# A change to a kernel

A Trainium2 kernel in raw Bass. Each change is traced through the code before it is run; then its result is given, and at the end why.

## The inputs

From the reference program:

~~~python
kernel_name = 'mk_hybrid_d2_jaxref_r8_ac4a48'
~~~

The reference program's inputs, by name, type and shape:

~~~text
L0_attn_a_x: float32 [1, 2048, 128]
L0_attn_a_Wk: float32 [128, 128]
L0_attn_a_Wq: float32 [128, 128]
L0_attn_a_Wv: float32 [128, 128]
L0_attn_a_Wu: float32 [128, 128]
L0_attn_a_bu: float32 [128]
L0_attn_b_norm_g: float32 [128]
L0_attn_b_norm_b: float32 [128]
L0_attn_b_in_proj_w: float32 [512, 128]
L0_attn_b_conv_w: float32 [256, 4]
L0_attn_b_conv_b: float32 [256]
L0_attn_b_x_proj_w: float32 [40, 256]
L0_attn_b_dt_proj_w: float32 [256, 8]
L0_attn_b_dt_proj_b: float32 [256]
L0_attn_b_log_A: float32 [256, 16]
L0_attn_b_Dp: float32 [256]
L0_attn_b_out_proj_w: float32 [128, 256]
L0_ffn_w12: float32 [8, 512, 128]
L0_ffn_w3: float32 [8, 128, 256]
L0_ffn_gate_w: float32 [8, 128]
L1_attn_a_Wq: float32 [128, 128]
L1_attn_a_Wk: float32 [128, 128]
L1_attn_a_Wv: float32 [128, 128]
L1_attn_a_Wo: float32 [128, 128]
L1_attn_a_bo: float32 [128]
L1_attn_b_W_in: float32 [384, 128]
L1_attn_b_W_out: float32 [128, 128]
L1_attn_b_W_g1: float32 [128, 128]
L1_attn_b_W_g2: float32 [128, 128]
L1_attn_b_ln_w: float32 [128]
L1_ffn_gate_w: float32 [16, 128]
L1_ffn_e_bias: float32 [16]
L1_ffn_gate_proj: float32 [16, 64, 128]
L1_ffn_up_proj: float32 [16, 64, 128]
L1_ffn_down_proj: float32 [16, 128, 64]
L1_ffn_shared_gate_w: float32 [64, 128]
L1_ffn_shared_up_w: float32 [64, 128]
L1_ffn_shared_down_w: float32 [128, 64]
~~~

## The kernel

This version passes the check below. Parts that the changes do not touch are left out, as marked.

~~~python
from contextlib import ExitStack
import numpy as np
import concourse.bass as bass
from concourse import mybir
ALU = mybir.AluOpType
ACT = mybir.ActivationFunctionType
F32 = mybir.dt.float32
BF16 = mybir.dt.bfloat16
F32R = mybir.dt.float32r
U32 = mybir.dt.uint32
AX_X = mybir.AxisListType.X
P = 128
T = 2048
NT = T // P
CH = 512
NC_ = T // CH
TPC = CH // P
EPS = 1e-5
HEADS = 16
HD = P // HEADS
E0, H0, TOP0 = 8, 256, 2
DI, DS, DCONV, DTR = 256, 16, 4, 8
# ... lines 23 to 29 left out
        self.sem, self.n = sem, 0
    def mark(self, ins):
        self.n += 1
        ins.then_inc(self.sem, 1)
    def wait(self, eng):
        eng.wait_ge(self.sem, self.n)
# ... lines 36 to 38 left out
class Core:
# ... lines 40 to 45 left out
    def sem(self, name):
        self.stage_sems.append(self.nc.alloc_semaphore(name=name))
        return self.stage_sems[-1]
    def sb(self, name, shape, dt=F32):
        return self.ctx.enter_context(self.nc.sbuf_tensor(name, shape, dt))
# ... lines 51 to 54 left out
def tile_of(a, t):
    return a[:, t * P:(t + 1) * P]
# ... lines 57 to 59 left out
        self.core = core
# ... lines 61 to 75 left out
        cols = slice(c * CH, (c + 1) * CH)
        self.core.nc.vector.tensor_tensor(self.x_low[:, cols], self.core.xnT[:, cols],
                                          self.x_high[:, cols].bitcast(F32), ALU.subtract).then_inc(self.x_cut, 1)
    def matmul(self, bank, u, cols, chunk):
        nc = self.core.nc
        nc.tensor.matmul(bank, self.w_high[:, u, cols], self.x_high[:, chunk], start=True, stop=False)
        nc.tensor.matmul(bank, self.w_low[:, u, cols], self.x_high[:, chunk], start=False, stop=False)
        return nc.tensor.matmul(bank, self.w_high[:, u, cols], self.x_low[:, chunk], start=False, stop=True)
class ChunkNorm:
    def __init__(self, core, name, banks, early=0, early_bank=None, gain=None, shift=None):
        self.core, self.src, self.out, self.outT = core, core.x, core.xn, core.xnT
# ... lines 87 to 89 left out
        def sb(n, shape):
            return core.sb(f"{name}_{n}", shape)
# ... lines 92 to 98 left out
        sem, name = self.core.sem, self.name
# ... lines 100 to 109 left out
    def stat_rows(self, dve, c):
        nc, line = self.core.nc, self.core.dve_line
        tiles = range(c * TPC, (c + 1) * TPC)
        for t in tiles:
            line.mark(nc.vector.bn_stats(self.stats[:, t, :], self.src[:, t, :]))
        line.wait(dve)
        for t in tiles:
            line.mark(nc.vector.bn_aggr(self.mv[:, t, :], self.stats[:, t, :]))
        line.wait(dve)
        part = slice(c * TPC, (c + 1) * TPC)
        nc.vector.tensor_scalar(self.veps[:, part], self.mv[:, part, 1], EPS, None, ALU.add).then_inc(self.var_ready, 1)
# ... lines 121 to 134 left out
        nc, core = self.core.nc, self.core
# ... lines 136 to 144 left out
        cols = slice(c * CH, (c + 1) * CH)
# ... lines 146 to 153 left out
        cols = slice(c * CH, (c + 1) * CH)
# ... lines 155 to 157 left out
class MergedNorm(ChunkNorm):
# ... lines 159 to 163 left out
    def stat_rows(self, dve, c):
        nc, line = self.core.nc, self.core.dve_line
        part = slice(c * TPC, (c + 1) * TPC)
        for t in range(c * TPC, (c + 1) * TPC):
            line.mark(nc.vector.bn_stats(self.stats[:, t, :], self.src[:, t, :]))
        line.wait(dve)
        for t in range(c * TPC, (c + 1) * TPC):
            line.mark(nc.vector.bn_aggr(self.mv[:, t, :], self.stats[:, t, :]))
        line.wait(dve)
        nc.vector.tensor_scalar(self.var[:, 0, part], self.mv[:, part, 1], EPS, None, ALU.add).then_inc(self.var_ready, 1)
        nc.vector.tensor_scalar(self.var[:, 1, part], self.mv[:, part, 1], 1.0 + EPS, EPS * EPS, ALU.mult,
                                ALU.add).then_inc(self.var_ready, 1)
# ... lines 176 to 189 left out
def softmax_attention(core, ln, following):
    nc, w = core.nc, core.w
    SCALE = float(HD) ** -0.5
    NPART, KROWS = 3, 6 * HD
    HALF = P // 2
    ROWS = HALF + KROWS + NPART
    QPARTS = ((0, 3), (0, 2), (0, 1))
    KTIMES = (3, 2, 1)
    RING = 4
# ... lines 199 to 208 stand in the diff
        xn, xnT = core.xn, core.xnT
        idle = sb("idle", [P, CH], BF16)
        K_BANK, Q_BANK, V_BANK = (0, 1, 2, 3), (6, 4, 5, 6), (4, 5, 6, 4)
        v_all = sb("v_all", [P, NT, P])
        v_head = [sb(f"v_head{i}", [P, NT, VROWS]) for i in range(NBUF)]
        qst = [sb(f"q_stack{i}", [P, T], BF16) for i in range(NBUF)]
        kst = [sb(f"k_stack{i}", [P, T], BF16) for i in range(NBUF)]
        ones = sb("ones", [NPART, T], BF16)
        probs = sb("probs", [P, RING, T])
        mx = sb("row_max", [P, NT, 2])
        neg_max = sb("neg_max", [P, 32])
        nmT = sb("neg_maxT", [P, 32])
        nm_rest = sb("neg_max_rest", [P, 32])
# ... lines 222 to 236 stand in the diff
        k_first = core.sem("a_k_first")
        q_first = core.sem("a_q_first")
# ... lines 239 to 250 left out
        first_high = core.sem("a_first_high")
# ... lines 252 to 255 left out
        stacked = [core.sem(f"a_stacked{i}") for i in range(NBUF)]
        p1_done = core.sem("a_pass1_scores")
        max_done = core.sem("a_max_done")
        nm_found = core.sem("a_nm_found")
        nm_turned = core.sem("a_nm_turned")
        nm_line = core.sem("a_nm_line")
        nm_ready = core.sem("a_nm_ready")
        m_stored = core.sem("a_max_stored")
        m_loaded = [core.sem(f"a_max_loaded{i}") for i in range(NBUF)]
        v_staged = core.sem("a_v_staged")
        s_done = core.sem("a_scores")
        exp_done = core.sem("a_exp")
        pv_done = core.sem("a_pv")
# ... lines 269 to 275 stand in the diff
        late_placed = core.sem("a_late_placed")
# ... lines 277 to 282 stand in the diff
        STACK = 2 * 16 * (len(QPARTS) + len(KTIMES))
        FIRST = 16 * sum(KTIMES)
        EARLY = ("Wk0", "Wq0", "Wv0", "bu", "Wu0")
        @block.sync
        def _(sp):
# ... lines 288 to 313 left out
            def load_stack(head, par):
                for low in (0, HALF):
                    row = low
                    for first, n in QPARTS:
                        sp.dma_start(qst[par][row:row + n * HD, :],
                                     qd[head, first:first + n].rearrange("p s t -> (p s) t")).then_inc(stacked[par], 16)
                        row += n * HD
                    row = low
                    for part, n in enumerate(KTIMES):
# ... lines 323 to 373 stand in the diff
            ln.root(pool, 0)
            for name, sign in (("Wk0", -1), ("Wq0", 1)):
                core.loaded(pool, name)
# ... lines 377 to 384 left out
            for c in range(1, NC_):
# ... lines 386 to 390 left out
                nc.gpsimd.tensor_tensor(parts[:, 0, 2, cols], whole[0][:, cols], parts[:, 0, 1, cols],
                                        ALU.subtract).then_inc(q_third, 1)
            pool.wait_ge(v_copied, NC_)
            pool.wait_ge(ones_set, NBUF + 2)
            def stage_v(head, par):
                nc.gpsimd.tensor_copy(v_head[par][:, :, 0:HD], v_all[:, :, bass.ds(head * HD, HD)]).then_inc(v_staged, 1)
# ... lines 397 to 433 stand in the diff
        def _(pe):
            def find_k(c):
# ... lines 436 to 464 left out
            find_q(1)
            find_q(2)
# ... lines 467 to 542 stand in the diff
                cols = slice(c * CH, (c + 1) * CH)
                act.wait_ge(k_found, c + 1)
                nc.scalar.copy(parts[:, 1, 0, cols], core.ps[:, K_BANK[c], :]).then_inc(k_first, 1)
            def second_k(c):
                cols = slice(c * CH, (c + 1) * CH)
                act.wait_ge(k_rest, c + 1)
                nc.scalar.copy(parts[:, 1, 1, cols], whole[1][:, cols]).then_inc(k_second, 1)
# ... lines 550 to 581 left out
            second_q(3)
            for g in range(NC_):
# ... lines 584 to 613 stand in the diff
            nc.vector.memset(core.ps[:, O_BANK, :], 0.0).then_inc(core.o_zeroed, 1)
            line.after(dve, nc.vector.memset(neg_max[:], 0.0))
            def rest_k(c):
                cols = slice(c * CH, (c + 1) * CH)
                dve.wait_ge(k_first, c + 1)
                nc.vector.tensor_tensor(whole[1][:, cols], core.ps[:, K_BANK[c], :], parts[:, 1, 0, cols],
                                        ALU.subtract).then_inc(k_rest, 1)
# ... lines 621 to 646 left out
            nc.vector.tensor_tensor(parts[:, 0, 2, cols], whole[0][:, cols], parts[:, 0, 1, cols],
                                    ALU.subtract).then_inc(q0_third, 1)
            rest_k(2)
            third_k(1)
# ... lines 651 to 692 stand in the diff
    ne = scores.shape[-1]
    kth = top8[:, :, k - 1:k].to_broadcast([P, NT, ne])
    line.mark(nc.vector.tensor_tensor(work["gt"][:], scores, kth, ALU.is_gt))
    line.after(dve, nc.vector.tensor_tensor(work["eq"][:], scores, kth, ALU.is_equal))
    line.mark(nc.vector.tensor_tensor_scan(out=work["nth"][:].rearrange("p t e -> p (t e)"),
# ... lines 698 to 706 left out
def experts_top2(core, tag, ln, following):
    nc, w = core.nc, core.w
    NH = H0 // P
    LAST = NC_ * E0
    UP, DOWN, SCORES, SCRATCH = 0, 4, 6, 7
    with ExitStack() as ctx:
        def sb(name, shape, dt=F32):
            return ctx.enter_context(nc.sbuf_tensor(f"{tag}_{name}", shape, dt))
# ... lines 715 to 717 left out
        scores = sb("scores", [P, TPC, E0])
# ... lines 719 to 723 left out
        probs = sb("probs", [P, NT, E0])
# ... lines 725 to 745 left out
        def _(pe):
            def score(c):
                pe.wait_ge(ln.T_ready, c + 1)
                if c:
                    pe.wait_ge(scores_taken, c)
                for k in range(TPC):
                    last = nc.tensor.matmul(core.ps[:, SCORES, k * E0:(k + 1) * E0], tile_of(xnT, c * TPC + k),
                                            w["gate0"][:], start=True, stop=True)
                last.then_inc(scored, 1)
# ... lines 755 to 917 left out
def selective_scan(core, ln, following):
# ... lines 919 to 921 left out
    with ExitStack() as ctx:
        def sb(name, shape, dt=F32):
            return ctx.enter_context(nc.sbuf_tensor(f"s_{name}", shape, dt))
# ... lines 925 to 932 left out
        ones = sb("ones", [1, CH])
        xs = [[sb(f"xs{i}{d}", [P, CH]) for d in range(ND)] for i in range(2)]
# ... lines 935 to 946 left out
        RING = 4
# ... lines 948 to 989 left out
        out_done = core.sem("s_out")
        x_added = core.sem("s_x_added")
        UNITS = DS * ND
        A_BANKS, C_BANK, Y_BANK, T_BANKS = (0, 1), 2, 4, (4, 5)
        CONV_BANKS, DT_BANKS, Z_BANKS, XP_BANK, O_BANK = (6, 3), (6, 3), (3, 7), 7, 6
# ... lines 995 to 1124 left out
            def project_out(c):
                pe.wait_ge(y_done, ND * (c + 1))
                pe.wait_ge(delta_done, min(ND * (c + 1) + 1, ND * NC_))
                for k in range(TPC):
                    for d in range(ND):
                        last = nc.tensor.matmul(core.ps[:, O_BANK, k * P:(k + 1) * P], yT[d][:, k * P:(k + 1) * P],
                                                w["out_proj"][:, d, :], start=d == 0, stop=d == ND - 1)
                last.then_inc(out_done, 1)
# ... lines 1133 to 1316 left out
            def add_out(c):
                dve.wait_ge(out_done, c + 1)
                dve.wait_ge(x_grown, TPC * (c + 1))
                xc = core.x[:, c * TPC:(c + 1) * TPC, :].rearrange("p t d -> p (t d)")
                nc.vector.tensor_tensor(xc, xc, core.ps[:, O_BANK, :], ALU.add).then_inc(x_added, 1)
# ... lines 1322 to 1388 left out
        def sb(name, shape, dt=F32):
            return ctx.enter_context(nc.sbuf_tensor(f"l_{name}", shape, dt))
# ... lines 1391 to 1416 left out
        out_done = core.sem("l_out")
# ... lines 1418 to 1556 left out
    UNITS = PAIRS + 1
# ... lines 1558 to 1560 left out
    LAST = NC_ * UNITS
    with ExitStack() as ctx:
        def sb(name, shape, dt=F32):
            return ctx.enter_context(nc.sbuf_tensor(f"{tag}_{name}", shape, dt))
# ... lines 1565 to 1568 left out
        scores = sb("scores", [P, NT, E1])
# ... lines 1570 to 1578 left out
        probs = sb("probs", [P, NT, E1])
# ... lines 1580 to 1636 left out
            def score(c):
                pe.wait_ge(ln.T_ready, c + 1)
                if c:
                    pe.wait_ge(ln.x_cut, c + 1)
                bank = SCRATCH if c else DOWN
                for k in range(TPC):
                    last = nc.tensor.matmul(core.ps[:, bank, k * E1:(k + 1) * E1], tile_of(xnT, c * TPC + k),
                                            w["gate1"][:], start=True, stop=True)
                last.then_inc(scored, 1)
# ... lines 1646 to 1892 left out
def gated_linear_attention(core, ln, following):
# ... lines 1894 to 1897 left out
    RING, RING_BANK = 4, 4
# ... lines 1899 to 1902 left out
    with ExitStack() as ctx:
        def sb(name, shape, dt=F32):
            return ctx.enter_context(nc.sbuf_tensor(f"g_{name}", shape, dt))
# ... lines 1906 to 1951 left out
        out_done = core.sem("g_out")
# ... lines 1953 to 2070 left out
            def project_out(g):
                pe.wait_ge(o_copied, g + 1)
                if g >= 2:
                    pe.wait_ge(added, g - 1)
                for k in range(TPC):
                    last = nc.tensor.matmul(core.ps[:, 2 + g % 2, k * P:(k + 1) * P], tile_of(o_T, g * TPC + k),
                                            mixed[:], start=True, stop=True)
                last.then_inc(out_done, 1)
# ... lines 2079 to 2169 left out
        def _(dve):
# ... lines 2171 to 2212 left out
            def grow(g):
# ... lines 2214 to 2216 left out
                for t in range(g * TPC + 1, min((g + 1) * TPC + 1, NT)):
# ... lines 2218 to 2220 left out
                    else:
                        dve.wait_ge(state_done, t - 1)
                        ins = nc.vector.scalar_tensor_tensor(out=states[:, t, :], in0=states[:, t - 1, :],
# ... lines 2224 to 2226 left out
            def open_gate(g):
                dve.wait_ge(o_done, g + 1)
                dve.wait_ge(proj_used, NUMBER["gate", g] + 1)
                tiles = slice(g * TPC, (g + 1) * TPC)
# ... lines 2231 to 2241 left out
            def add_out(g):
# ... lines 2243 to 2261 left out
            line.wait(dve)
            following.stat_rows(dve, 0)
            open_gate(2)
            add_out(1)
            open_gate(3)
            following.norm_rows(dve, 0)
            add_out(2)
# ... lines 2269 to 2279 stand in the diff
    "w3": ("L0_ffn_w3", lambda a: a.reshape(E0, P, H0 // P, P).transpose(3, 0, 2, 1)),
    "norm_g": ("L0_attn_b_norm_g", lambda a: a[:, None]),
    "norm_b": ("L0_attn_b_norm_b", lambda a: a[:, None]),
    "in_proj": ("L0_attn_b_in_proj_w", lambda a: a.T),
    "conv_w": ("L0_attn_b_conv_w", lambda a: np.broadcast_to(a.T, (P, DCONV, DI))),
    "conv_b": ("L0_attn_b_conv_b", lambda a: a.reshape(ND, P).T),
    "x_bc": ("L0_attn_b_x_proj_w", lambda a: np.tile(a[DTR:].T, (1, 3)).reshape(ND, P, 3 * 2 * DS).transpose(1, 0, 2)),
# ... lines 2287 to 2321 left out
def stack(nc, x, out, weights, ident, stages):
    with ExitStack() as ctx:
        core = Core(nc, ctx)
        core.ps = ctx.enter_context(nc.psum_tensor("ps", [P, 8, CH], F32))
        core.x = core.sb("x_res", [P, NT, P])
        core.xn = core.sb("xn", [P, NT, P])
        core.xnT_wide = core.sb("xnT", [P, LEFT + T])
        core.xnT = core.xnT_wide[:, LEFT:]
        core.ident = core.sb("ident", [P, P])
        core.one = core.sb("one", [P, 1])
        core.o_zeroed = core.sem("o_zeroed")
        ident_in, out_stored = core.sem("ident_in"), core.sem("out_stored")
        core.ident_in, core.x_in = ident_in, [core.sem(f"x_in{c}") for c in range(NC_)]
# ... lines 2335 to 2338 left out
        def loaded(eng, *names):
            for n in names:
                eng.wait_ge(w_loaded[n], 16)
# ... lines 2342 to 2344 left out
        core.loaded = loaded
        core.load_weights = load_weights
# ... lines 2347 to 2354 left out
        core.out, core.out_stored = out, out_stored
# ... lines 2356 to 2366 left out
        core.stage_sems = []
# ... lines 2368 to 2392 left out
        return nc.dram_tensor(name, a.shape, mybir.dt.from_np(a.dtype), kind="ExternalInput").ap()
# ... lines 2394 to 2404 left out
~~~

## The check

Each version is built for the chip and then run in the instruction-level simulator with its race detector on. The run must end, and the outputs must be finite and agree with the reference within bounds. A version can fail by a data race, a semaphore race, a deadlock, NaN or inf, wrong values, a read of memory that it has not written, or a refusal by the build. The simulator fills memory that was never written with NaN and refuses most reads of bytes that still belong to an earlier tile. The race detector takes semaphore waits and drains, with what follows from them, as order. Queue order serves between TensorE's matmuls and transposes, except in the row-tile case below; on another engine it does not order a compute instruction's write after an earlier compute instruction's read, whatever the distance. It also counts as data races, when nothing orders them, two engines on one PSUM bank and 32-partition quadrant, reads included; two matmuls from different row tiles of one tiling mode into one bank and quadrant; and two Pool instructions in which different Q7 cores both read or both write the same 16 partitions, the cores being counted from each operand's start partition. A wait on an engine's compute instruction covers its earlier compute instructions. Most reads of SBUF or PSUM bytes last written under another tensor's name are refused, padding included.

## Change 1, to the kernel above

~~~diff
--- before.py
+++ after.py
@@ -199,10 +199,44 @@
     LAG_S = NT + 4
     LAG_V = LAG_S + 2
     NBUF = 3
-    BODY = NBUF * NT
-    LOOPED = (HEADS - 1) // NBUF
+    HALVED, HASTE = 11, 186
+    PAIR, QUARTER = 2, CH // 2
+    LAST = HEADS - 1
     S_BANK, S_RING, O_BANK = 4, 3, 7
+    UNITS = HEADS * NT
+    OF_HEAD, OF_HALF = NC_ * NT, NC_ * NT // 2
+    ENTRIES = HEADS * OF_HEAD
     VROWS = 2 * HD
+    entries = [(head, kt, c) for head in range(HEADS)
+               for cs in (((0, 1), (2, 3)) if head >= HALVED else ((0, 1, 2, 3),))
+               for kt in range(NT) for c in cs]
+    def group_size(n):
+        return PAIR if n >= HALVED * OF_HEAD else NC_
+    def group_of(n):
+        split = HALVED * OF_HEAD
+        return n // NC_ if n < split else split // NC_ + (n - split) // PAIR
+    def rounds_ahead(head):
+        return head + max(0, head - HALVED)
+    def halves(head):
+        return range(2) if head >= HALVED else (None,)
+    def loads_of_max(head, half):
+        rounds = sum(len(halves(h)) for h in range(head % NBUF, head, NBUF))
+        return rounds + 1 + (half or 0)
+    def known_from(n):
+        head, half = n // OF_HEAD, n % OF_HEAD // OF_HALF
+        return head * NT + (LAG_S if head < HALVED else (half + 1) * (NT // 2) + LAG_S - NT)
+    issued = []
+    for gs in range(UNITS):
+        n = issued[-1] if issued else 0
+        if gs >= LAG_S:
+            most = n + NC_ + (gs >= HASTE and gs % 2 == 0)
+            while n < most and known_from(n) <= gs:
+                n += 1
+        issued.append(n)
+    TAIL = issued[-1]
+    TAIL_BANKS = tuple(S_BANK + (TAIL + i) % S_RING for i in range(S_RING)) + (0, 1)
+    LAST_HALF_BANK = 2
+    OUT_BANKS, END_BANKS = (3, 7), (0, 1, 4, 5)
     with ExitStack() as ctx:
         def sb(name, shape, dt=F32):
             return ctx.enter_context(nc.sbuf_tensor(name, shape, dt))
@@ -222,15 +256,19 @@
         nm_parts = sb("neg_max_parts", [P, NPART, 32], BF16)
         by_one = sb("by_one", [P, 32])
         o_sb = sb("o_sb", [P, CH])
+        o_last = [sb(f"o_last{i}", [P, QUARTER]) for i in range(2)]
+        rden_rows = sb("rden_rows", [P, QUARTER])
         whole = [probs[:, i, :] for i in range(2)]
         parts = sb("parts", [P, 2, NPART, T], BF16)
         attT, den = sb("attT", [P, T]), xnT
         late = sb("late", [P, 2, P])
-        FULL = (HEADS - 1) * HD
+        MOST, FULL = (HEADS - 2) * HD, (HEADS - 1) * HD
+        last_rden = sb("last_rden", [P, NT])
         qd = nc.dram_tensor("q_parts_dram", (HEADS, NPART, HD, T), BF16).ap()
         kd = nc.dram_tensor("k_parts_dram", (HEADS, NPART, HD, T), BF16).ap()
         md = [nc.dram_tensor(f"max_dram{i}", (NPART, T), BF16).ap() for i in range(NBUF)]
-        od = nc.dram_tensor("o_dram", (2, HEADS, HD, T), F32).ap()
+        od = nc.dram_tensor("o_dram", (HEADS, VROWS, T), F32).ap()
+        rdd = nc.dram_tensor("rden_dram", (HEADS - 2, T), F32).ap()
         k_found = core.sem("a_k_found")
         q_found = core.sem("a_q_found")
         v_found = core.sem("a_v_found")
@@ -269,7 +307,12 @@
         evacuated = core.sem("a_evacuated")
         o_stored = core.sem("a_o_stored")
         fin_loaded = core.sem("a_fin_loaded")
-        cleared = core.sem("a_cleared")
+        den_loaded = core.sem("a_den_loaded")
+        rden_stored = core.sem("a_rden_stored")
+        rden_loaded = core.sem("a_rden_loaded")
+        half_added = core.sem("a_half_added")
+        low_ones_placed = core.sem("a_low_ones_placed")
+        low_loaded = core.sem("a_low_loaded")
         late_loaded = core.sem("a_late_loaded")
         late_rden = core.sem("a_late_rden")
         late_ready = core.sem("a_late_ready")
@@ -277,6 +320,9 @@
         rden_ready = core.sem("a_rden_ready")
         att_ready = core.sem("a_att_ready")
         out_done = core.sem("a_out_done")
+        out_added = core.sem("a_out_added")
+        last_done = core.sem("a_last_done")
+        last_rden_ready = core.sem("a_last_rden_ready")
         bias_added = core.sem("a_bias_added")
         block = ctx.enter_context(nc.Block())
         O_STORE = 16 * NC_
@@ -323,51 +369,72 @@
                         sp.dma_start(kst[par][row:row + n * HD, :],
                                      kd[head, part:part + 1].to_broadcast([n, HD, T])).then_inc(stacked[par], 16)
                         row += n * HD
-            def store_max(head, par):
-                sp.wait_ge(nm_ready, head + 1)
+            def store_max(head, half=None):
+                par, rounds = head % NBUF, rounds_ahead(head) + (half or 0)
+                cols = slice(0, T) if half is None else slice(half * T // 2, (half + 1) * T // 2)
+                tiles = NT if half is None else NT // 2
+                sp.wait_ge(nm_ready, rounds + 1)
                 for b in range(P // 32):
-                    sp.dma_start(md[par].rearrange("p (j b i) -> b j p i", b=P // 32, i=32)[b],
-                                   nm_parts[32 * b:32 * b + NT, :, :]).then_inc(m_stored, 16)
-                sp.wait_ge(m_stored, (head + 1) * 64)
-                sp.dma_start(qst[par][HALF + KROWS:ROWS, :], md[par]).then_inc(m_loaded[par], 16)
+                    sp.dma_start(md[par][:, cols].rearrange("p (j b i) -> b j p i", b=P // 32, i=32)[b],
+                                   nm_parts[32 * b:32 * b + tiles, :, :]).then_inc(m_stored, 16)
+                sp.wait_ge(m_stored, (rounds + 1) * 64)
+                sp.dma_start(qst[par][HALF + KROWS:ROWS, cols], md[par][:, cols]).then_inc(m_loaded[par], 16)
+                if head == LAST:
+                    sp.dma_start(qst[par][KROWS:KROWS + NPART, cols], md[par][:, cols]).then_inc(low_loaded, 16)
             def store_o(head):
                 sp.wait_ge(evacuated, head + 1)
                 for c in range(NC_):
-                    sp.dma_start(od[:, head, :, c * CH:(c + 1) * CH],
-                                 o_sb[32 * c:32 * c + VROWS, :]).then_inc(o_stored, 16)
+                    if head < HALVED:
+                        sp.dma_start(od[head, :, c * CH:(c + 1) * CH],
+                                     o_sb[32 * c:32 * c + VROWS, :]).then_inc(o_stored, 16)
+                    else:
+                        sp.dma_start(od[head].rearrange("r (f g n) -> g r f n", f=2, g=NC_)[c],
+                                     o_sb[32 * c:32 * c + VROWS, :].rearrange("r (f n) -> r f n", f=2)).then_inc(o_stored, 16)
+            def next_stack(head):
+                sp.wait_ge(s_done, (head - NBUF + 1) * OF_HEAD)
+                load_stack(head, head % NBUF)
             for head in range(NBUF):
                 if head:
                     load_stack(head, head)
                 sp.dma_start(kst[head][HALF + KROWS:ROWS, :], ones[:]).then_inc(ones_placed, 16)
-            store_max(0, 0)
+            store_max(0)
             core.load_weights(sp, [name for name in w if name not in EARLY])
+            sp.dma_start(kst[LAST % NBUF][KROWS:KROWS + NPART, :], ones[:]).then_inc(low_ones_placed, 16)
             for head in range(1, NBUF - 1):
-                store_max(head, head)
+                store_max(head)
             store_o(0)
-            for j in range(1, LOOPED):
-                for par in range(NBUF):
-                    sp.wait_ge(s_done, j * (4 * BODY) + (par + 1 - NBUF) * 4 * NT)
-                    load_stack(j * NBUF + par, par)
-                    store_max(j * NBUF + (par - 1), (par - 1) % NBUF)
-                    store_o(j * NBUF + (par - 2))
-            sp.wait_ge(s_done, (HEADS - NBUF) * 4 * NT)
-            load_stack(HEADS - 1, (HEADS - 1) % NBUF)
-            store_max(HEADS - 2, (HEADS - 2) % NBUF)
-            store_o(HEADS - 3)
-            store_max(HEADS - 1, (HEADS - 1) % NBUF)
-            store_o(HEADS - 2)
+            for head in range(NBUF, HALVED + 1):
+                next_stack(head)
+                store_max(head - 1)
+                store_o(head - 2)
+            for head in range(HALVED + 1, LAST):
+                next_stack(head)
+                store_max(head - 1, 0)
+                if head == LAST - 1:
+                    next_stack(LAST)
+                store_max(head - 1, 1)
+                store_o(head - 2)
+            store_max(LAST - 1, 0)
+            store_max(LAST - 1, 1)
+            store_o(LAST - 2)
+            sp.wait_ge(o_stored, O_STORE * (HEADS - 2))
+            sp.dma_start(rden_rows[0:MOST, :],
+                         od[0:HEADS - 2, HD].rearrange("h (k n) -> h k n", n=QUARTER)).then_inc(den_loaded, 16)
+            sp.dma_start(attT[0:MOST, :], od[0:HEADS - 2, 0:HD]).then_inc(fin_loaded, 16)
+            store_max(LAST, 0)
+            store_max(LAST, 1)
+            sp.wait_ge(rden_ready, 1)
+            sp.dma_start(rdd.rearrange("h (k n) -> (h k) n", n=QUARTER), rden_rows[0:MOST, :]).then_inc(rden_stored, 16)
+            store_o(LAST - 1)
+            sp.wait_ge(rden_stored, 16)
+            sp.dma_start(den[0:MOST, :], rdd.unsqueeze(1).to_broadcast([HEADS - 2, HD, T])).then_inc(rden_loaded, 16)
             sp.wait_ge(o_stored, O_STORE * (HEADS - 1))
-            sp.wait_ge(cleared, 2)
-            for which, dst in enumerate((attT, den)):
-                sp.dma_start(dst[0:FULL, :], od[which, 0:HEADS - 1]).then_inc(fin_loaded, 16)
-            store_o(HEADS - 1)
-            sp.wait_ge(o_stored, O_STORE * HEADS)
             for which in range(2):
                 sp.dma_start(late[:, which, :],
-                             od[which, HEADS - 1].rearrange("s (k n) -> (s k) n", n=P)).then_inc(late_loaded, 16)
-            sp.wait_ge(att_ready, NC_)
+                             od[LAST - 1, which * HD:(which + 1) * HD].rearrange("s (k n) -> (s k) n",
+                                                                                 n=P)).then_inc(late_loaded, 16)
             sp.wait_ge(late_ready, 1)
-            sp.dma_start(attT[FULL:P, :].rearrange("s (k n) -> s k n", n=P), late[:, 0, :]).then_inc(late_placed, 16)
+            sp.dma_start(attT[MOST:FULL, :].rearrange("s (k n) -> s k n", n=P), late[:, 0, :]).then_inc(late_placed, 16)
         @block.gpsimd
         def _(pool):
             ln.set_power(pool)
@@ -397,37 +464,36 @@
             def round_to(out, a):
                 return nc.gpsimd.tensor_tensor(out, a, by_one[:], ALU.mult)
             def cut_max(head):
-                pool.wait_ge(nm_turned, head + 1)
-                if not isinstance(head, int) or head:
-                    pool.wait_ge(m_stored, head * 64)
-                round_to(nm_parts[:, 0, :], nmT[:]).then_inc(nm_line, 1)
-                pool.wait_ge(nm_line, head * 4 + 1)
-                nc.gpsimd.tensor_tensor(nm_rest[:], nmT[:], nm_parts[:, 0, :], ALU.subtract).then_inc(nm_line, 1)
-                pool.wait_ge(nm_line, head * 4 + 2)
-                round_to(nm_parts[:, 1, :], nm_rest[:]).then_inc(nm_line, 1)
-                pool.wait_ge(nm_line, head * 4 + 3)
-                nc.gpsimd.tensor_tensor(nm_rest[:], nm_rest[:], nm_parts[:, 1, :], ALU.subtract).then_inc(nm_line, 1)
-                pool.wait_ge(nm_line, head * 4 + 4)
-                round_to(nm_parts[:, 2, :], nm_rest[:]).then_inc(nm_ready, 1)
+                for half in halves(head):
+                    rounds = rounds_ahead(head) + (half or 0)
+                    pool.wait_ge(nm_turned, rounds + 1)
+                    if rounds:
+                        pool.wait_ge(m_stored, rounds * 64)
+                    round_to(nm_parts[:, 0, :], nmT[:]).then_inc(nm_line, 1)
+                    pool.wait_ge(nm_line, rounds * 4 + 1)
+                    nc.gpsimd.tensor_tensor(nm_rest[:], nmT[:], nm_parts[:, 0, :], ALU.subtract).then_inc(nm_line, 1)
+                    pool.wait_ge(nm_line, rounds * 4 + 2)
+                    round_to(nm_parts[:, 1, :], nm_rest[:]).then_inc(nm_line, 1)
+                    pool.wait_ge(nm_line, rounds * 4 + 3)
+                    nc.gpsimd.tensor_tensor(nm_rest[:], nm_rest[:], nm_parts[:, 1, :], ALU.subtract).then_inc(nm_line, 1)
+                    pool.wait_ge(nm_line, rounds * 4 + 4)
+                    round_to(nm_parts[:, 2, :], nm_rest[:]).then_inc(nm_ready, 1)
             for head in range(NBUF):
                 stage_v(head, head)
-            for a in (attT, den):
-                nc.gpsimd.memset(a[:], 1.0).then_inc(cleared, 1)
             core.loaded(pool, "bu")
             pool.wait_ge(ln.normed, NT)
             for t in range(NT):
                 nc.gpsimd.tensor_tensor(core.x[:, t, :], core.x[:, t, :], w["bu"][:], ALU.add).then_inc(bias_added, 1)
             for head in range(NBUF - 1):
                 cut_max(head)
-            for j in range(1, LOOPED):
-                for par in range(NBUF):
-                    pool.wait_ge(pv_done, j * BODY + (par + 1 - NBUF) * NT)
-                    stage_v(j * NBUF + par, par)
-                    cut_max(j * NBUF + (par - 1))
-            pool.wait_ge(pv_done, (HEADS - NBUF) * NT)
-            stage_v(HEADS - 1, (HEADS - 1) % NBUF)
-            for head in range(HEADS - 2, HEADS):
-                cut_max(head)
+            for head in range(NBUF, HEADS):
+                if head == LAST:
+                    cut_max(head - 1)
+                pool.wait_ge(pv_done, group_of((head - NBUF + 1) * OF_HEAD))
+                stage_v(head, head % NBUF)
+                if head < LAST:
+                    cut_max(head - 1)
+            cut_max(LAST)
             following.set_power(pool)
             following.root(pool, 0)
         @block.tensor
@@ -467,76 +533,143 @@
             pe.wait_ge(q_rest, 1)
             find_q(3)
             core.loaded(pe, "Wv0")
-            def slot(j, gs, maxima=True, scores=True, values=True):
-                first_body = isinstance(j, int) and j == 0
+            weighed = 0
+            def weigh_values(entry):
+                nonlocal weighed
+                while weighed < ENTRIES and weighed + group_size(weighed) <= entry:
+                    head, kt, c = entries[weighed]
+                    buf, half = head % NBUF, c // PAIR
+                    split = head >= HALVED
+                    bank = LAST_HALF_BANK if head == LAST and half else O_BANK
+                    if kt == 0 and c == 0:
+                        pe.wait_ge(v_staged, head + 1)
+                        if head:
+                            pe.wait_ge(evacuated, head)
+                    if kt == 0 and bank == LAST_HALF_BANK:
+                        pe.wait_ge(max_done, 2 * UNITS)
+                    size = group_size(weighed)
+                    pe.wait_ge(exp_done, weighed + size)
+                    ring, at = weighed // NC_ % RING, weighed % NC_ * CH
+                    wide = size * CH // NC_
+                    out = half * wide if split and bank == O_BANK else 0
+                    for g in range(NC_):
+                        last = nc.tensor.matmul(core.ps[32 * g:32 * g + VROWS, bank, out:out + wide], v_head[buf][:, kt, :],
+                                                probs[:, ring, at + g * wide:at + (g + 1) * wide],
+                                                start=kt == 0, stop=kt == NT - 1)
+                    last.then_inc(pv_done, 1)
+                    weighed += size
+            def wait_max(n):
+                head, kt, c = entries[n]
+                half = c // PAIR if head >= HALVED else None
+                if n == 0:
+                    pe.wait_ge(first_high, 32)
+                if kt == 0 and c in (0, PAIR) and not (half is None and c):
+                    pe.wait_ge(m_loaded[head % NBUF], 16 * loads_of_max(head, half))
+                    if head == LAST:
+                        pe.wait_ge(low_loaded, 16 * (half + 1))
+            def score(n):
+                head, kt, c = entries[n]
+                buf = head % NBUF
+                wait_max(n)
+                if n >= S_RING:
+                    pe.wait_ge(exp_done, n - S_RING + 1)
+                nc.tensor.matmul(core.ps[:, S_BANK + n % S_RING, :], kst[buf][HALF:ROWS, kt * P:(kt + 1) * P],
+                                 qst[buf][HALF:ROWS, c * CH:(c + 1) * CH], start=True, stop=True).then_inc(s_done, 1)
+            def tail_score(n):
+                i = n - TAIL
+                head, kt, c = entries[n]
+                buf = head % NBUF
+                wait_max(n)
+                if i < S_RING:
+                    pe.wait_ge(exp_done, n - S_RING + 1)
+                elif i < len(TAIL_BANKS):
+                    pe.wait_ge(max_done, 2 * UNITS - 1)
+                else:
+                    pe.wait_ge(exp_done, n - len(TAIL_BANKS) + 1)
+                rows = slice(0, KROWS + NPART) if i % 2 else slice(HALF, ROWS)
+                nc.tensor.matmul(core.ps[:, TAIL_BANKS[i % len(TAIL_BANKS)], :], kst[buf][rows, kt * P:(kt + 1) * P],
+                                 qst[buf][rows, c * CH:(c + 1) * CH], start=True, stop=True).then_inc(s_done, 1)
+            def project_half(half, g, bank):
+                for k in range(2):
+                    last = nc.tensor.matmul(core.ps[:, bank, k * (P + 1):(k + 1) * (P + 1)],
+                                            o_last[half][32 * g:32 * g + VROWS, k * P:(k + 1) * P],
+                                            w["Wu_last"][32 * g:32 * g + VROWS, :], start=True, stop=True)
+                last.then_inc(last_done, 1)
+            def project_first_half(g):
+                if g == 0:
+                    core.loaded(pe, "Wu0", "Wu_last")
+                    pe.wait_ge(evacuated, HEADS)
+                    pe.wait_ge(max_done, 2 * UNITS)
+                if g >= len(OUT_BANKS):
+                    pe.wait_ge(half_added, 2 * (g - len(OUT_BANKS) + 1))
+                project_half(0, g, OUT_BANKS[g % len(OUT_BANKS)])
+            def project_out(g):
+                if g == 0:
+                    pe.wait_ge(att_ready, NC_)
+                    pe.wait_ge(late_placed, 16)
+                if g < len(OUT_BANKS):
+                    pe.wait_ge(half_added, 2 * (NC_ - len(OUT_BANKS) + g + 1))
+                else:
+                    pe.wait_ge(out_added, g - len(OUT_BANKS) + 1)
+                for k in range(TPC):
+                    last = nc.tensor.matmul(core.ps[:, OUT_BANKS[g % len(OUT_BANKS)], k * P:(k + 1) * P],
+                                            attT[0:FULL, (g * TPC + k) * P:(g * TPC + k + 1) * P], w["Wu0"][0:FULL, :],
+                                            start=True, stop=True)
+                last.then_inc(out_done, 1)
+            def slot(gs):
                 def find(b, r):
-                    buf, u = gs // NT % NBUF, gs % NT
+                    head, u = gs // NT, gs % NT
+                    buf = head % NBUF
                     if u == 0 and b == 0 and r == 0:
-                        if buf:
-                            pe.wait_ge(stacked[buf], j * STACK + STACK)
-                        elif first_body:
+                        if head:
+                            pe.wait_ge(stacked[buf], STACK * (head // NBUF + (buf > 0)))
+                        else:
                             pe.wait_ge(k_low, FIRST)
-                        else:
-                            pe.wait_ge(stacked[buf], j * STACK)
-                    if first_body and buf == 0 and u in (0, TPC, 2 * TPC) and b == 0 and r == 0:
+                    if head == 0 and u in (0, TPC, 2 * TPC) and b == 0 and r == 0:
                         pe.wait_ge(q_low[u // TPC], FIRST)
-                    if r == 0 and (not first_body or gs):
-                        pe.wait_ge(max_done, j * (2 * BODY) + (2 * gs + b - 1))
+                    if r == 0 and gs:
+                        pe.wait_ge(max_done, 2 * gs + b - 1)
                     key = (2 * b + r) * CH
                     last = nc.tensor.matmul(core.ps[:, 2 * b + r, :], qst[buf][0:KROWS, u * P:(u + 1) * P],
                                             kst[buf][0:KROWS, key:key + CH], start=True, stop=True)
                     if r:
                         last.then_inc(p1_done, 1)
-                def score(c):
-                    m = gs - LAG_S
-                    buf, kt = m // NT % NBUF, m % NT
-                    if kt == 0 and c == 0:
-                        pe.wait_ge(m_loaded[buf], j * 16 + 16 * (m // BODY + 1))
-                        if first_body and m == 0:
-                            pe.wait_ge(first_high, 32)
-                    n = 4 * m + c
-                    if not first_body or n >= S_RING:
-                        pe.wait_ge(exp_done, j * (4 * BODY) + (n - S_RING + 1))
-                    nc.tensor.matmul(core.ps[:, S_BANK + n % S_RING, :], kst[buf][HALF:ROWS, kt * P:(kt + 1) * P],
-                                     qst[buf][HALF:ROWS, c * CH:(c + 1) * CH], start=True, stop=True).then_inc(s_done, 1)
+                first, end = issued[gs - 1] if gs else 0, issued[gs]
                 for c in range(NC_):
-                    if maxima:
-                        find(c // 2, c % 2)
-                    if scores:
-                        score(c)
-                if values:
-                    m = gs - LAG_V
-                    buf, kt = m // NT % NBUF, m % NT
-                    if kt == 0:
-                        pe.wait_ge(v_staged, j * NBUF + (m // NT + 1))
-                        if not first_body or m:
-                            pe.wait_ge(evacuated, j * NBUF + m // NT)
-                    pe.wait_ge(exp_done, j * (4 * BODY) + 4 * (m + 1))
-                    for c in range(NC_):
-                        last = nc.tensor.matmul(core.ps[32 * c:32 * c + VROWS, O_BANK, :], v_head[buf][:, kt, :],
-                                                probs[:, m % RING, c * CH:(c + 1) * CH],
-                                                start=kt == 0, stop=kt == NT - 1)
-                    last.then_inc(pv_done, 1)
-            for gs in range(BODY):
+                    find(c // 2, c % 2)
+                    if first + c < end:
+                        score(first + c)
+                for n in range(first + NC_, end):
+                    score(n)
+                weigh_values(end - 2 * NC_)
+            for gs in range(UNITS):
                 if gs == LAG_S:
                     pe.wait_ge(ones_placed, 16 * NBUF)
                     pe.wait_ge(v_copied, NC_)
-                slot(0, gs, True, gs >= LAG_S, gs >= LAG_V)
+                slot(gs)
                 if gs in range(2, 2 + NC_):
                     find_v(gs - 2)
-            for j in range(1, LOOPED):
-                for gs in range(BODY):
-                    slot(j, gs)
-            for gs in range(NT + LAG_V):
-                slot(LOOPED, gs, gs < NT, gs < NT + LAG_S)
-            core.loaded(pe, "Wu0")
-            pe.wait_ge(att_ready, NC_)
-            pe.wait_ge(late_placed, 16)
+            pe.wait_ge(low_ones_placed, 16)
+            for n in range(TAIL, ENTRIES):
+                tail_score(n)
+                if n % 2:
+                    weigh_values(n + 1 - 2 * NC_)
+                left = ENTRIES - n
+                if left in (18, 17):
+                    project_first_half(18 - left)
+                if left in (14, 13):
+                    project_first_half(16 - left)
+                if left == 9:
+                    project_out(0)
+                if left == 5:
+                    project_out(1)
+            project_out(2)
+            weigh_values(ENTRIES - PAIR)
+            project_out(3)
+            weigh_values(ENTRIES)
+            pe.wait_ge(evacuated, HEADS + 1)
             for g in range(NC_):
-                for k in range(TPC):
-                    last = nc.tensor.matmul(core.ps[:, g, k * P:(k + 1) * P], tile_of(attT, g * TPC + k), w["Wu0"][:],
-                                            start=True, stop=True)
-                last.then_inc(out_done, 1)
+                project_half(1, g, END_BANKS[g])
         @block.scalar
         def _(act):
             def first_k(c):
@@ -584,30 +717,26 @@
                 act.wait_ge(v_found, g + 1)
                 nc.scalar.copy(v_all[:, g * TPC:(g + 1) * TPC, :],
                                core.ps[:, V_BANK[g], :].rearrange("p (k d) -> p k d", d=P)).then_inc(v_copied, 1)
-            def unit(j, us, first=False):
-                if not first:
-                    act.wait_ge(pv_done, j * BODY + (us - (RING - 1)))
-                for c in range(NC_):
-                    n = us * NC_ + c
-                    act.wait_ge(s_done, j * (4 * BODY) + (n + 1))
-                    nc.scalar.activation(probs[:, us % RING, c * CH:(c + 1) * CH], core.ps[:, S_BANK + n % S_RING, :],
-                                         ACT.Exp).then_inc(exp_done, 1)
-            def evacuate(head):
-                act.wait_ge(pv_done, head * NT + NT)
-                if not isinstance(head, int) or head:
-                    act.wait_ge(o_stored, head * O_STORE)
-                nc.scalar.copy(o_sb[:], core.ps[:, O_BANK, :]).then_inc(evacuated, 1)
             act.wait_ge(core.o_zeroed, 1)
-            def body(j, units, first=False):
-                for us in range(units):
-                    if us % NT == 2 and not (first and us == 2):
-                        evacuate(j * NBUF + (us // NT - 1))
-                    unit(j, us, first and us < RING)
-            body(0, BODY, first=True)
-            for j in range(1, LOOPED):
-                body(j, BODY)
-            body(LOOPED, NT)
-            evacuate(HEADS - 1)
+            for n in range(ENTRIES):
+                head, kt, c = entries[n]
+                if n % OF_HEAD == 2 * NC_ and head:
+                    act.wait_ge(pv_done, group_of(head * OF_HEAD))
+                    if head > 1:
+                        act.wait_ge(o_stored, (head - 1) * O_STORE)
+                    nc.scalar.copy(o_sb[:], core.ps[:, O_BANK, :]).then_inc(evacuated, 1)
+                if n == LAST * OF_HEAD + OF_HALF + 2 * NC_:
+                    act.wait_ge(pv_done, group_of(LAST * OF_HEAD + OF_HALF))
+                    nc.scalar.copy(o_last[0][:], core.ps[:, O_BANK, 0:QUARTER]).then_inc(evacuated, 1)
+                size = group_size(n)
+                if n >= RING * NC_ and n % size == 0:
+                    act.wait_ge(pv_done, group_of(n + size - 1 - RING * NC_) + 1)
+                act.wait_ge(s_done, n + 1)
+                bank = S_BANK + n % S_RING if n < TAIL else TAIL_BANKS[(n - TAIL) % len(TAIL_BANKS)]
+                nc.scalar.activation(probs[:, n // NC_ % RING, n % NC_ * CH:(n % NC_ + 1) * CH], core.ps[:, bank, :],
+                                     ACT.Exp).then_inc(exp_done, 1)
+            act.wait_ge(pv_done, group_of(ENTRIES))
+            nc.scalar.copy(o_last[1][:], core.ps[:, LAST_HALF_BANK, 0:QUARTER]).then_inc(evacuated, 1)
         @block.vector
         def _(dve):
             line = core.dve_line
@@ -651,42 +780,68 @@
             rest_k(3)
             third_k(2)
             third_k(3)
-            def maxima(head, first_unit):
-                for u in range(NT):
-                    for b in range(2):
-                        dve.wait_ge(p1_done, first_unit * 2 + (2 * u + b + 1))
-                        nc.vector.tensor_reduce(mx[:, u, b:b + 1], core.ps[:, 2 * b:2 * b + 2, :],
-                                                mybir.AxisListType.XY, ALU.max).then_inc(max_done, 1)
-                dve.wait_ge(max_done, head * (2 * NT) + 2 * NT)
-                nc.vector.tensor_reduce(neg_max[:, 0:NT], mx[:], AX_X, ALU.max, negate=True).then_inc(nm_found, 1)
-                dve.wait_ge(nm_found, head + 1)
-                if not isinstance(head, int) or head:
-                    dve.wait_ge(nm_ready, head)
-                nc.vector.transpose(nmT[:], neg_max[:]).then_inc(nm_turned, 1)
-                dve.wait_ge(nm_turned, head + 1)
+            def maxima(head):
+                for half in halves(head):
+                    rounds = rounds_ahead(head) + (half or 0)
+                    tiles = range(NT) if half is None else range(half * NT // 2, (half + 1) * NT // 2)
+                    for u in tiles:
+                        for b in range(2):
+                            dve.wait_ge(p1_done, (head * NT + u) * 2 + b + 1)
+                            nc.vector.tensor_reduce(mx[:, u, b:b + 1], core.ps[:, 2 * b:2 * b + 2, :],
+                                                    mybir.AxisListType.XY, ALU.max).then_inc(max_done, 1)
+                    dve.wait_ge(max_done, (head * NT + tiles[-1] + 1) * 2)
+                    nc.vector.tensor_reduce(neg_max[:, 0:len(tiles)], mx[:, tiles[0]:tiles[-1] + 1, :], AX_X, ALU.max,
+                                            negate=True).then_inc(nm_found, 1)
+                    dve.wait_ge(nm_found, rounds + 1)
+                    if rounds:
+                        dve.wait_ge(nm_ready, rounds)
+                    nc.vector.transpose(nmT[:], neg_max[:]).then_inc(nm_turned, 1)
+                    dve.wait_ge(nm_turned, rounds + 1)
             for head in range(HEADS):
-                maxima(head, head * NT)
+                maxima(head)
+            dve.wait_ge(den_loaded, 16)
+            nc.vector.reciprocal(rden_rows[0:MOST, :], rden_rows[0:MOST, :]).then_inc(rden_ready, 1)
+            dve.wait_ge(fin_loaded, 16)
+            dve.wait_ge(rden_loaded, 16)
             for c in range(NC_):
                 cols = slice(c * CH, (c + 1) * CH)
-                if c == 0:
-                    dve.wait_ge(cleared, 2)
-                    dve.wait_ge(fin_loaded, 32)
-                nc.vector.reciprocal(den[:, cols], den[:, cols]).then_inc(rden_ready, 1)
-                dve.wait_ge(rden_ready, c + 1)
-                nc.vector.tensor_tensor(attT[:, cols], attT[:, cols], den[:, cols], ALU.mult).then_inc(att_ready, 1)
+                nc.vector.tensor_tensor(attT[0:MOST, cols], attT[0:MOST, cols], den[0:MOST, cols],
+                                        ALU.mult).then_inc(att_ready, 1)
             dve.wait_ge(late_loaded, 32)
             nc.vector.reciprocal(late[:, 1, :], late[:, 1, :]).then_inc(late_rden, 1)
             dve.wait_ge(late_rden, 1)
             nc.vector.tensor_tensor(late[:, 0, :], late[:, 0, :], late[:, 1, :], ALU.mult).then_inc(late_ready, 1)
             dve.wait_ge(bias_added, NT)
-            for g in range(NC_):
+            def add_half(half, g, bank):
+                n, t = half * NC_ + g, (half * NC_ + g) * 2
+                dve.wait_ge(last_done, n + 1)
+                outs = core.ps[:, bank, 0:2 * (P + 1)].rearrange("p (k n) -> p k n", n=P + 1)
+                nc.vector.reciprocal(last_rden[:, t:t + 2], outs[:, :, P]).then_inc(last_rden_ready, 1)
+                dve.wait_ge(last_rden_ready, n + 1)
+                for k in range(2):
+                    nc.vector.scalar_tensor_tensor(out=core.x[:, t + k, :], in0=outs[:, k, 0:P],
+                                                   scalar=last_rden[:, t + k:t + k + 1], in1=core.x[:, t + k, :],
+                                                   op0=ALU.mult, op1=ALU.add).then_inc(half_added, 1)
+            def add_out(g):
                 dve.wait_ge(out_done, g + 1)
                 xs = core.x[:, g * TPC:(g + 1) * TPC, :]
-                line.mark(nc.vector.tensor_tensor(xs, xs, core.ps[:, g, :].rearrange("p (k d) -> p k d", d=P), ALU.add))
-                if g == 0:
-                    line.wait(dve)
-                    following.stat_rows(dve, 0)
+                nc.vector.tensor_tensor(xs, xs,
+                                        core.ps[:, OUT_BANKS[g % len(OUT_BANKS)], :].rearrange("p (k d) -> p k d", d=P),
+                                        ALU.add).then_inc(out_added, 1)
+            for g in range(NC_):
+                add_half(0, g, OUT_BANKS[g % len(OUT_BANKS)])
+            dve.wait_ge(half_added, 2 * NC_)
+            add_out(0)
+            dve.wait_ge(out_added, 1)
+            following.stat_rows(dve, 0)
+            add_out(1)
+            add_out(2)
             following.norm_rows(dve, 0)
+            add_out(3)
+            dve.wait_ge(out_added, NC_)
+            for g in range(NC_):
+                add_half(1, g, END_BANKS[g])
+            dve.wait_ge(half_added, NT)
             line.wait(dve)
 def pick_top(core, dve, scores, top8, keep, work, k):
     nc, line = core.nc, core.dve_line
@@ -2269,11 +2424,18 @@
             add_out(3)
             dve.wait_ge(added, NC_)
             line.wait(dve)
+def last_head_rows(a):
+    rows = np.zeros((P, P + 1), np.float32)
+    for c in range(NC_):
+        rows[32 * c:32 * c + HD, 0:P] = a.T[(HEADS - 1) * HD:]
+        rows[32 * c + HD, P] = 1.0
+    return rows
 WEIGHTS = {
     "Wq0": ("L0_attn_a_Wq", lambda a: a.T),
     "Wk0": ("L0_attn_a_Wk", lambda a: a.T),
     "Wv0": ("L0_attn_a_Wv", lambda a: a.T),
     "Wu0": ("L0_attn_a_Wu", lambda a: a.T),
+    "Wu_last": ("L0_attn_a_Wu", last_head_rows),
     "bu": ("L0_attn_a_bu", lambda a: np.broadcast_to(a, (P, P))),
     "gate0": ("L0_ffn_gate_w", lambda a: a.T),
     "w12": ("L0_ffn_w12", lambda a: a.transpose(2, 0, 1)),
~~~

### Trace

1. Hunks in order.
 - Constants: `entries`, `group_size`, `group_of`, `rounds_ahead`, `loads_of_max`, `issued`, `TAIL`, `TAIL_BANKS`, `LAST_HALF_BANK = 2`, `OUT_BANKS`, `END_BANKS`.
 - Buffers: `o_last`, `rden_rows`, `last_rden`, `od` reshaped, `rdd` new.
 - Semaphores: `cleared` goes; `den_loaded`, `rden_stored`, `rden_loaded`, `half_added`, `low_loaded`, `out_added`, `last_done` and others arrive.
 - SP: `store_max` by half, stack order, normalization DMAs.
 - Pool: `cut_max` by half; memsets dropped.
 - PE: variable score issue, split PV, tail banks, last-head projection.
 - ACT: entry loop. DVE: half maxima, new ending.
 - Weights: `Wu_last`.

2. Schedule by hand. `LAG_S` is 20. At gs=20, `issued` is 4; at gs=185 it is 4*166 = 664. From 186 on, even slots add five: 669, 673, ..., gs=193 gives 700, gs=194 gives 705. Head 11 starts at entry 704, so its first score is in slot 194. Head 12 starts at 768: gs=207 gives 763, gs=208 gives 768, so entry 768 is issued in slot 209. Correction to any reading that places it in 208: that slot ends before 768. Head 13 (832) falls in slot 223 (831 to 835). Head 14 (896) falls in slot 237. Head 15 stops at 960 in slot 251 because `known_from` is 252. `TAIL` is 978.

3. Can the evacuation deadlock? ACT, before exp 64h+8, waits for all PV of earlier heads. Score 64h+11 needs that exp. The danger is a five-entry slot whose first entry is 64h+7, since only `end - 8` = 64h-1 has been weighed by then. First entries near the heads: 709 (+5), 772 (+4), 835 (+3), 898 (+2), then 903 (+7) at gs=239. Slot 239 is odd, so it issues four entries, 903 to 906; score 906 needs only exp 903. No cycle.

4. Ring reuse. Exp n waits for `group_of(n + size - 1 - RING * NC_) + 1`. At n=704 this is group_of(689)+1 = 173, the quad holding 688 and 689. PE has weighed to at least `first - 11`, and a slot's last score needs PV only through about `first - 12`. This closes.

5. Split PV. Entries (0,1) cover 1024 queries, cut into four groups of 256. Columns go to `half * wide`, and `od[head].rearrange("r (f g n) -> g r f n", ...)` matches. The second half's `start` clears bits in bank 7, but the first half has finished accumulating and data survives, as the Trainium skill's PSUM page states. The last head's second half uses bank 2 after `max_done` reaches `2 * UNITS`.

6. Tail banks. i=0..2 wait for exp n-3; banks 0 and 1 wait for `max_done` 511, which is the last b=0 maximum; from i=5 on the wait covers exp n-5. Row tiles alternate (partition 0 or 64), and a bank is reused at i+5 with the other parity, but only after ACT has read it. `project_half` uses row tiles 32g; g=2 waits for `half_added` 2 before bank 3 is reused. No bank conflict is found.

7. New reads. Rows 48 to 50 of `kst[0]` come from `ones` (`low_ones_placed`), those of `qst[0]` from `low_loaded`. `attT` rows 0:112 come from `fin_loaded`, 112:120 from `late_placed`, and PE reads `attT[0:FULL, :]` with FULL=120, so dropping the memsets leaves nothing unwritten. `Wu_last` row 32c+8 gives the denominator in column 128; two blocks of 129 columns fit one bank. Output tile (half*4+g)*2+k agrees with query order.

8. SP, Pool and DVE cycles. SP's `next_stack(LAST)` needs s_done 832, reached in slot 223, before the head 13 second half is needed at 864. Pool's `stage_v(14)` waits for PV of 768, weighed in slot 210, before head 13's maxima block anything. The ending needs late_loaded, which needs evacuated 15 at entry 968, then DVE, then PE at left=9. No wait points back.

9. `store_max` and `m_loaded`. Both halves of a head load with `.then_inc(m_loaded[par], 16)`. PE waits for half 0 at `16 * loads_of_max(head, half)`. For head 11 the parity has heads 2, 5, 8 before it, so the half-0 wait is 64 and the half-1 wait is 80. Question: must the half-0 load have landed before the half-1 load is issued?

10. Between those two DMAs SP does `sp.wait_ge(nm_ready, rounds + 1)`, four stores, and `sp.wait_ge(m_stored, (rounds + 1) * 64)`. `nm_ready` comes from Pool, which waits for `nm_turned` and for `m_stored`, the DRAM stores of half 0, not its load. `nm_turned` comes from DVE after `p1_done` for tiles 8 to 15, whose finds PE issues in slots 184 to 191. PE's wait for `m_loaded[2] >= 64` stands at entry 704, in slot 194, behind those finds. So no wait on half 0's load precedes the issue of half 1's load.

11. Both loads' increments may therefore be unordered on `m_loaded[2]`, counting from 48. The wait for 64 can be filled by increments from half 1. The Trainium skill's DMA page says exactly this of two in-flight DMAs sharing a semaphore, and that placing both on one queue does not order their completion. Could the intervening `m_stored` wait order it? It names the store DMAs; it does not show the earlier load's own increment on `m_loaded[2]`, and the check takes semaphore waits as order.

12. Other heads. Head 12: finds end at slot 207, its wait is in slot 209, so the same exposure on `m_loaded[0]`. Head 13: the wait at entry 832 sits in slot 223 after `find(0, 1)` and before `find(1, 0)`, so half 1's maximum follows it; ordered. Head 14 (slot 237, finds to 239) and head 15 (slot 252, finds to 255) are ordered too, and with them `low_loaded`. `o_stored` is safe, because ACT waits for the previous head's stores before the next evacuation.

13. Weighing. Arithmetic, banks, coverage and the wait graph hold. The one fault is the half-0 wait of head 11, then of head 12: a count that two unordered DMAs can both feed. It is present in the order graph on every run, though the values may come out right when loads land in turn. The residual doubt is whether the detector credits DMA completions on one issuing queue with an order. The forecast is a semaphore race on `m_loaded`.

Verdict before the run: it fails with a semaphore race (chance of passing: 36 in 100).

### Result

The version failed with a semaphore race.

~~~text
SemaphoreRace: PE (I-4491) waits for semaphore $199 a_max_loaded2 >= 64, which can be met by SP (I-458) (incremented it to 64) and also by SP (I-465) (incremented it to 80): on hardware the wait may pass after either.
~~~

## Trying a fix

Step 11 found this: `a_max_loaded2 >= 64` is head 11's half-0 wait; I-458 (to 64) is its half-0 load and I-465 (to 80) its half-1 load. SP must wait between them; in `store_max` this also mends head 12, which step 12 names.

~~~diff
--- before.py
+++ after.py
@@ -379,4 +379,6 @@
                                    nm_parts[32 * b:32 * b + tiles, :, :]).then_inc(m_stored, 16)
                 sp.wait_ge(m_stored, (rounds + 1) * 64)
+                if half:
+                    sp.wait_ge(m_loaded[par], 16 * loads_of_max(head, 0))
                 sp.dma_start(qst[par][HALF + KROWS:ROWS, cols], md[par][:, cols]).then_inc(m_loaded[par], 16)
                 if head == LAST:
~~~

The half-1 increments now come after the 64 counted for head 11, and after the 80 for head 12, so PE's wait cannot be filled early. SP waits only for a load it has already issued, so no cycle arises. `low_loaded` is already ordered, since head 15's finds for half 1 follow PE's wait. The remaining risk is a fault in the long new ending that this report hid. Chance of passing: 77 in 100.

The patched version passed the check.

The run confirms that the added wait removes the report and that the check finds no other fault in the patched version; the patched version was not run on a chip. The patch cures the fault. For heads 13 to 15 half 1's load was already issued after PE's wait for half 0's. "SP must wait between them" is too strong: issuing half 1 after PE's wait would do. "head 15's finds for half 1 follow PE's wait" holds for the last ones: tiles 8 to 11 are found in slots 248 to 251.

## Why change 1 failed

An increment that a wait did not count is safe when ordered after the wait, or after the increments that it counted; half 1's load had neither order. Before the change each head had one load, and the next load of that parity followed finds that PE issued after its wait. The skill's DMA page reports stale data measured where two DMAs in flight share one semaphore.

The trace in hindsight. Steps 9 to 11 decided it, and the result agrees with their recount. The result settles step 13's doubt for this wait: the increments of these two loads, issued in turn by SP, get no order credited. Head 12's exposure in step 12 is a second instance, never reported by a run of its own. The patched version does not have it, since the wait in `store_max` serves every parity. The orders claimed for heads 13 to 15 hold on recount. Step 8's remark about Pool, "before head 13's maxima block anything", is only asserted.

To carry over. When one DMA per round is split into two on the same semaphore, check that the consumer's wait for the first, or a wait for the first's full count, precedes the issue of the second through some chain of waits. A wait on other DMAs in between need not order the first's increments on the shared semaphore.
